# A change to a kernel

A Trainium2 kernel in raw Bass. Each change is traced through the code before it is run; then its result is given, and at the end why.

## The inputs

From the reference program:

~~~python
kernel_name = 'mk_macaron_d1_jaxref_r8_068b1b'
_drawn_inputs = setup_inputs
def setup_inputs(seed: int=0):
    np.random.seed(seed)
    _w = jnp.asarray
    def _L0_attn_setup():
        import jax, jax.numpy as jnp
        import numpy as np
        HEADS = 16
        PHI = (1.0 + np.sqrt(5.0)) / 2.0
        def phi_bias(L):
            pos = jnp.arange(L, dtype=jnp.float32) * PHI % 1.0
            dist = jnp.abs(pos[:, None] - pos[None, :])
            return jnp.log(jnp.exp(-dist) + 1e-08)
        key = jax.random.key(seed)
        k1, k2, k3, k4 = jax.random.split(key, 4)
        B, L, D = (2, 256, 128)
        x = jax.random.normal(k1, (B, L, D), dtype=jnp.float32)
        w_qkv = jax.random.normal(k2, (D, 3 * D), dtype=jnp.float32) * D ** (-0.5)
        w_proj = jax.random.normal(k3, (D, D), dtype=jnp.float32) * D ** (-0.5)
        b_proj = jax.random.normal(k4, (D,), dtype=jnp.float32) * 0.01
        return {'x': x, 'w_qkv': w_qkv, 'w_proj': w_proj, 'b_proj': b_proj}
    _L0_attn_in = _L0_attn_setup()
    def _L0_ffn_setup():
        import jax, jax.numpy as jnp
        import numpy as np
        DIM = 128
        HIDDEN = 512
        E = 8
        B, S = (2, 512)
        key = jax.random.key(seed)
        ks = jax.random.split(key, 8)
        sd = 1.0 / np.sqrt(DIM)
        sh = 1.0 / np.sqrt(HIDDEN)
        return {'x': jax.random.normal(ks[0], (B, S, DIM), dtype=jnp.float32), 'router_w': jax.random.uniform(ks[1], (DIM, E), jnp.float32, -sd, sd), 'router_b': jax.random.uniform(ks[2], (E,), jnp.float32, -sd, sd), 'w1': jax.random.uniform(ks[3], (E, DIM, 2 * HIDDEN), jnp.float32, -sd, sd), 'b1': jax.random.uniform(ks[4], (E, 2 * HIDDEN), jnp.float32, -sd, sd), 'w2': jax.random.uniform(ks[5], (E, HIDDEN, DIM), jnp.float32, -sh, sh), 'b2': jax.random.uniform(ks[6], (E, DIM), jnp.float32, -sh, sh)}
    _L0_ffn_in = _L0_ffn_setup()
    _d = {'L0_attn_x': _L0_attn_in['x'], 'L0_attn_w_qkv': _L0_attn_in['w_qkv'], 'L0_attn_w_proj': _L0_attn_in['w_proj'], 'L0_attn_b_proj': _L0_attn_in['b_proj'], 'L0_ffn_router_w': _L0_ffn_in['router_w'], 'L0_ffn_router_b': _L0_ffn_in['router_b'], 'L0_ffn_w1': _L0_ffn_in['w1'], 'L0_ffn_b1': _L0_ffn_in['b1'], 'L0_ffn_w2': _L0_ffn_in['w2'], 'L0_ffn_b2': _L0_ffn_in['b2']}
    _x0 = _d['L0_attn_x']
    _d['L0_attn_x'] = jax.random.normal(jax.random.fold_in(jax.random.key(seed), 1), (4, 1024, 128), dtype=_x0.dtype)
    del _x0
    return _d
def setup_inputs(seed=0):
    import zlib
    import numpy as np
    out = dict(_drawn_inputs(seed))
    spreads = {}
    factors = {'L0_attn_b_proj': 3.85, 'L0_ffn_b1': 3.219}
    for name, (base, spread) in spreads.items():
        noise = np.random.default_rng([zlib.crc32(name.encode()), seed]).standard_normal(out[name].shape)
        drawn = base * np.exp(spread * noise) if base else spread * noise
        out[name] = jnp.asarray(drawn.astype(out[name].dtype))
    for name, factor in factors.items():
        out[name] = (out[name] * factor).astype(out[name].dtype)
    return out
~~~

## The kernel

This version passes the check below. Parts that the changes do not touch are left out, as marked.

~~~python
from contextlib import ExitStack
import concourse.bass as bass
from concourse import mybir
P = 128
D = 128
B, L = 4, 1024
NTOK = B * L
NT = NTOK // P
HEADS, DH = 16, 8
NHEAD = B * HEADS
E, HID = 8, 512
ET = NT + E - 1
REGION = NTOK + P
SPARE = E - 1
ROW = 2 * D + 1
W1 = 2 * HID + 2 * HID // P
KT = L // P
HALF = 512
# ... lines 19 to 24 left out
SLOTS = 5
PARTS = "mhl", "hml"
STORES = 4
SROWS = 4 * DH
DIMSTEP = HEADS * 2 * L
# ... lines 30 to 36 stand in the diff
ALU = mybir.AluOpType
ACT = mybir.ActivationFunctionType
AX = mybir.AxisListType
F32 = mybir.dt.float32
BF16 = mybir.dt.bfloat16
I32 = mybir.dt.int32
# ... lines 43 to 50 left out
    def sb(self, name, shape, dt=F32):
        return self.ctx.enter_context(self.nc.sbuf_tensor(name, shape, dt))
# ... lines 53 to 56 left out
def scatter_group(nc, pool, d, g, n):
    row = ROW
    for t in range(4 * n, 4 * n + 4):
        pool.indirect_dma_start(
            out=d.sorted[g.turn], out_offset=bass.IndirectOffsetOnAxis(ap=g.pos[:, t:t + 1], axis=0),
            in_=g.rows[:, t * row:(t + 1) * row], in_offset=None).then_inc(g.s_put, 16)
class Plan:
    def __init__(self, m, tag, counts):
        self.cnt, self.pad, self.end, self.step, self.top, self.gap = (
            m.sb(f"{n}_{tag}", [P, E]) for n in ("cnt", "pad", "end", "step", "top", "gap"))
        self.whole = m.sb(f"whole_{tag}", [P, E], I32)
        self.before, self.below = m.sb(f"before_{tag}", [P, ET, E]), m.sb(f"below_{tag}", [P, ET, E])
        self.eidf, self.rows, self.limit = (m.sb(f"{n}_{tag}", [P, ET]) for n in ("eidf", "rows", "limit"))
        self.s_cnt = m.sem(f"s_cnt_{tag}")
        self.counts = counts
def fill_regions(sp, d, turn, done):
    to = bass.AP(tensor=d.sorted[turn].tensor, offset=0, ap=[[ROW, P], [REGION * ROW, E], [1, ROW]])
    rows = bass.AP(tensor=d.padding.tensor, offset=0, ap=[[ROW, P], [P * ROW, E], [1, ROW]])
    sp.dma_start(to, rows).then_inc(done, 16)
def fill_spare(sp, d, turn, done):
    sp.dma_start(d.sorted[turn][E * REGION:, :], d.padding[E * P:, :]).then_inc(done, 16)
def plan_tiles(nc, dve, g, p):
# ... lines 79 to 81 left out
    dve.drain()
    nc.vector.tensor_scalar(p.pad[:], p.cnt[:], float(P - 1), None, ALU.add)
    nc.vector.tensor_scalar(p.top[:], p.cnt[:], -float(P), 0.0, ALU.add, ALU.max)
    dve.drain()
# ... lines 86 to 88 left out
    dve.drain()
# ... lines 90 to 92 left out
    dve.drain()
    nc.vector.tensor_copy(p.pad[:], p.whole[:])
    dve.drain()
    nc.vector.tensor_tensor_scan(p.end[:], g.const[:, C_ONE:C_ONE + E], p.pad[:], 0.0, ALU.mult, ALU.add)
    nc.vector.tensor_scalar(p.step[:], p.pad[:], -1.0, float(REGION), ALU.mult, ALU.add)
    dve.drain()
    nc.vector.tensor_tensor(p.before[:], p.end[:].unsqueeze(1).to_broadcast([P, ET, E]),
                            tile_row.unsqueeze(2).to_broadcast([P, ET, E]), ALU.is_le)
    dve.drain()
    nc.vector.tensor_reduce(p.eidf[:], p.before[:], AX.X, ALU.add)
    nc.vector.tensor_tensor(p.below[:], p.before[:], p.gap[:].unsqueeze(1).to_broadcast([P, ET, E]), ALU.mult)
    dve.drain()
# ... lines 105 to 108 left out
    dve.drain()
    nc.vector.tensor_reduce(p.rows[:], p.before[:], AX.X, ALU.add)
    nc.vector.tensor_scalar(p.limit[:], p.limit[:], p.top[:, 0:1], None, ALU.add)
    dve.drain()
    nc.vector.tensor_tensor(p.rows[:], p.rows[:], tile_row, ALU.add)
    dve.drain()
    nc.vector.tensor_tensor(g.trow[:], p.rows[0:1, :], p.limit[0:1, :], ALU.min)
    nc.vector.tensor_tensor(g.twice[:], p.rows[:], p.limit[:], ALU.subtract)
    dve.drain()
    nc.vector.tensor_scalar(g.twice[:], g.twice[:], g.const[:, C_PART:C_PART + 1], float(NTOK), ALU.is_gt,
                            ALU.mult)
def phase_first(nc, d, g):
    groups = NT // 4
    with ExitStack() as ctx:
# ... lines 123 to 125 left out
        def sb(name, shape, dt=F32):
            return m.sb(f"{name}_first", shape, dt)
        def banks(name):
            return [m.ps(f"{name}{s}_first", [P, HALF]) for s in range(2)]
        stats, mv = sb("stats", [P, 2, 4, 6]), sb("mv", [P, 2, 4, 2])
        var, std, rstd = (sb(n, [P, 2, 4]) for n in ("var", "std", "rstd"))
        xT = sb("xT", [P, 2, HALF])
        psT = banks("psT")
        s_var, s_std, s_xn, s_tp, s_xT, s_used = (
            sem(n) for n in ("var", "std", "xn", "tp", "xT", "used"))
        xn, xt = g.xn, g.xt
        s_src = [sem(f"src{n}") for n in range(groups)]
        psL = banks("psL")
        logit, eq, row = (sb(n, [P, 2, 4, E]) for n in ("logit", "eq", "row"))
        hot, upto = sb("hot", [P, 2, E, 5]), sb("upto", [P, 2, E, 5])
        best, pick, posf = (sb(n, [P, 2, 4]) for n in ("best", "pick", "posf"))
        s_upto, s_rank, s_read, s_pos = sem("upto"), sem("rank"), sem("read"), sem("pos")
# ... lines 143 to 170 left out
        def _(pool):
            pool.wait_ge(g.s_filled["a"], 16)
            for t in range(groups):
                pool.wait_ge(s_pos, t + 1)
# ... lines 175 to 178 left out
        def _(dve):
            def normalise(n):
                s = n % 2
                for j in range(4):
                    last = nc.vector.tensor_scalar(
                        xn[:, 4 * n + j, 0:D], xt[:, 4 * n + j, :],
                        mv[:, s, j, 0:1], rstd[:, s, j:j + 1], ALU.subtract, ALU.mult)
                last.then_inc(s_xn, 1)
            iota = g.const[:, C_IOTA:C_IOTA + E].unsqueeze(1).to_broadcast([P, 4, E])
            for t in range(-2, groups + 1):
                turned, fresh = t + 1, t + 2
                choose = live(t)
                place = live(t - 1)
# ... lines 192 to 197 left out
                if choose:
                    dve.wait_ge(s_used, t + 1)
# ... lines 200 to 202 left out
                if place:
                    dve.wait_ge(s_rank, t)
                    nc.vector.tensor_tensor(row[:, o], hot[:, o, :, 1:5].rearrange("p e j -> p j e"),
                                            psL[o][:, 4 * E:8 * E].rearrange("p (j e) -> p j e", e=E),
                                            ALU.mult).then_inc(s_read, 1)
                dve.drain()
# ... lines 209 to 212 left out
                dve.drain()
                if place:
                    nc.vector.tensor_copy(g.pos[:, 4 * t - 4:4 * t], posf[:, o]).then_inc(s_pos, 1)
# ... lines 216 to 218 left out
                if live(fresh):
                    dve.wait_ge(s_src[fresh], 16)
                    for j in range(4):
                        nc.vector.bn_stats(stats[:, s, j, :], xt[:, 4 * fresh + j, :])
                dve.drain()
# ... lines 224 to 228 left out
                dve.drain()
                if live(fresh):
                    nc.vector.tensor_scalar(var[:, s, :], mv[:, s, :, 1], LN_EPS, None, ALU.add)\
                        .then_inc(s_var, 1)
                if choose:
                    nc.vector.tensor_reduce(pick[:, s], eq[:, s], AX.X, ALU.min)
                    dve.drain()
# ... lines 236 to 239 left out
                    dve.drain()
# ... lines 241 to 244 left out
                if live(fresh):
                    dve.wait_ge(s_std, fresh + 1)
                    nc.vector.reciprocal(rstd[:, s, :], std[:, s, :])
                    dve.drain()
            plan_tiles(nc, dve, g, plan)
        @block.tensor
        def _(pe):
            pe.wait_ge(s_small, 3 * 16)
            def turn(n):
                s = n % 2
                pe.wait_ge(s_xn, n + 1)
                if n >= 2:
                    pe.wait_ge(s_xT, n - 1)
                for j in range(4):
                    last = nc.tensor.transpose(psT[s][:, j * D:(j + 1) * D], xn[:, 4 * n + j, 0:D], g.ident)
                last.then_inc(s_tp, 1)
            def use(n):
                s = n % 2
                pe.wait_ge(s_xT, n + 1)
                if n >= 2:
                    pe.wait_ge(s_read, n - 1)
                for j in range(4):
                    last = nc.tensor.matmul(psL[s][:, j * E:(j + 1) * E], xT[:, s, j * D:(j + 1) * D],
                                            g.wr[:], start=True, stop=True)
                last.then_inc(s_used, 1)
            def rank(n):
                s, at = n % 2, 4 * E
                pe.wait_ge(s_upto, n + 1)
                out = psL[s][:, at:at + 4 * E].rearrange("p (j e) -> p j e", e=E)
                nc.tensor.matmul(out, g.const[:, C_TRI:C_TRI + P],
                                 hot[:, s, :, 1:5].rearrange("p e j -> p j e"), start=True, stop=False)
                nc.tensor.matmul(out, g.const[:, C_ONE:C_ONE + P],
                                 upto[:, s, :, 0:4].rearrange("p e j -> p j e"), start=False,
                                 stop=True).then_inc(s_rank, 1)
                if n == groups - 1:
                    nc.tensor.matmul(psL[1 - s][:, 0:E], g.const[:, C_ONE:C_ONE + P], upto[:, s, :, 4],
                                     start=True, stop=True).then_inc(plan.s_cnt, 1)
# ... lines 282 to 288 left out
        def _(act):
            for t in range(-2, groups + 1):
                n, s = t + 1, (t + 1) % 2
                if live(n):
                    act.wait_ge(s_tp, n + 1)
                    if n >= 2:
                        act.wait_ge(s_used, n - 1)
                    nc.scalar.copy(xT[:, s, :], psT[s][:]).then_inc(s_xT, 1)
                n, s = t + 2, t % 2
                if live(n):
                    act.wait_ge(s_var, n + 1)
                    nc.scalar.activation(std[:, s, :], var[:, s, :], ACT.Sqrt).then_inc(s_std, 1)
def phase_attend(nc, d, g):
    groups = NT // 4
    with ExitStack() as ctx:
# ... lines 304 to 306 left out
        stats, mv = m.sb("stats_attend", [P, 2, 4, 6]), m.sb("mv_attend", [P, 2, 4, 2])
        var, std, rstd = (m.sb(f"{n}_attend", [P, 2, 4]) for n in ("var", "std", "rstd"))
        xn, xT = m.sb("xn_attend", [P, 2, HALF]), m.sb("xT_attend", [P, 2, HALF])
# ... lines 310 to 312 left out
        psT, psV = banks("psT"), banks("psV")
        psQ = [banks(f"psQ{z}") for z in range(2)]
        s_src = [m.sem(f"s_src{n}_attend") for n in range(groups)]
        s_var, s_std, s_xn, s_tp, s_xT = (m.sem(f"s_{n}_attend") for n in ("var", "std", "xn", "tp", "xT"))
# ... lines 317 to 354 left out
        def _(dve):
            nc.vector.tensor_scalar(minus[:], g.ident, -1.0, None, ALU.mult).then_inc(s_prep, 1)
            nc.vector.tensor_scalar(g.wqkv[:, 0:D], g.wqkv[:, 0:D], float(DH) ** -0.5, None, ALU.mult)\
                .then_inc(s_prep, 1)
            for t in range(-2, groups):
                n, s = t + 1, (t + 1) % 2
                if live(n):
                    if n >= 2:
                        dve.wait_ge(s_tp, n - 1)
# ... lines 364 to 369 left out
                if live(n):
# ... lines 371 to 373 left out
                    dve.drain()
                    for j in range(4):
                        nc.vector.bn_aggr(mv[:, s, j, :], stats[:, s, j, :])
                    dve.drain()
                    nc.vector.tensor_scalar(var[:, s, :], mv[:, s, :, 1], LN_EPS, None, ALU.add)\
                        .then_inc(s_var, 1)
# ... lines 380 to 387 left out
                if live(n):
                    dve.wait_ge(s_std, n + 1)
                    nc.vector.reciprocal(rstd[:, s, :], std[:, s, :])
                    dve.drain()
        @block.tensor
        def _(pe):
            pe.wait_ge(s_prep, 2)
            def project(n, z):
                s = n % 2
                if z == 0:
                    pe.wait_ge(s_xT, n + 1)
                if n >= 2:
                    pe.wait_ge(s_lo, 2 * n - 3 + z)
                nc.tensor.matmul(psQ[z][s][:], g.wqkv[:, z * D:(z + 1) * D], xT[:, s, :],
                                 start=True, stop=True).then_inc(s_qk, 1)
            for t in range(-2, groups):
# ... lines 404 to 427 left out
                if live(n):
                    pe.wait_ge(s_xn, n + 1)
                    if n >= 2:
                        pe.wait_ge(s_xT, n - 1)
# ... lines 432 to 434 left out
                    last.then_inc(s_tp, 1)
        @block.scalar
        def _(act):
            for t in range(-2, groups):
                n, s = t + 1, (t + 1) % 2
                if live(n):
                    act.wait_ge(s_tp, n + 1)
                    if n >= 2:
                        act.wait_ge(s_vp, n - 1)
                    nc.scalar.copy(xT[:, s, :], psT[s][:]).then_inc(s_xT, 1)
# ... lines 445 to 449 left out
                if live(n):
                    act.wait_ge(s_var, n + 1)
                    nc.scalar.activation(std[:, s, :], var[:, s, :], ACT.Sqrt).then_inc(s_std, 1)
# ... lines 453 to 461 left out
def phase_experts(nc, d, g, tag):
    to = d.results[tag]
    with ExitStack() as ctx:
# ... lines 465 to 478 left out
        S = {n: m.sem(f"s_{n}{tag}") for n in
             ("xt", "xsT", "w1s", "h", "sig", "hid", "id", "yp", "y", "go")}
# ... lines 481 to 486 left out
        def steps(eng, step):
            for i in range(1 - XBUF, XBUF):
                step(i, i, i, 0)
            with eng.Fori(0, LOOPS) as q:
                for r in range(XBUF, 2 * XBUF):
                    step(q * XBUF + r, r, None, q)
            for i in range(AFTER, T + 1):
                step(i, i, i, 0)
# ... lines 495 to 499 left out
        def _(sp):
            def step(i, r, at, q):
                if live(at, -3):
                    if later(at, -3, XBUF):
                        sp.wait_ge(S["xt"], i)
                        sp.wait_ge(S["id"], i)
                    n = (r + 3) % XBUF
                    row = sp.value_load(g.trow[0:1, bass.ds(i + 3, 1)], min_val=0,
                                        max_val=E * REGION + (SPARE - 1) * P)
                    sp.dma_start(xs[:, n, :], d.sorted[tag][bass.ds(row, P), :]).then_inc(s_xs[n], 16)
            steps(sp, step)
        @block.gpsimd
        def _(pool):
            def step(i, r, at, q):
                if live(at, 1):
                    s = (r + 1) % 2
                    pool.wait_ge(S["y"], i)
                    pool.sem_inc(S["go"], 1)
                    pool.indirect_dma_start(
                        out=to, in_=y[:, s, :], in_offset=None,
                        bounds_check=NTOK - 1, oob_is_err=False,
                        out_offset=bass.IndirectOffsetOnAxis(
                            ap=ids[:, (r + 3) % XBUF:(r + 3) % XBUF + 1], axis=0)).then_inc(s_st[s], 16)
# ... lines 523 to 526 left out
        def _(pe):
            pe.wait_ge(g.s_w, 48)
            def step(i, r, at, q):
# ... lines 530 to 541 left out
                if live(at, -1):
# ... lines 543 to 545 left out
                    nc.tensor.transpose(psX[:, 0:P], xs[:, (r + 1) % XBUF, 0:D], g.ident)\
                        .then_inc(S["xt"], 1)
# ... lines 548 to 559 left out
        def _(dve):
            dve.wait_ge(g.s_w, 48)
            nc.vector.tensor_scalar(g.b2, g.b2, 0.5, None, ALU.mult)
            dve.drain()
            def expert(i):
                return dve.value_load(g.eid[0:1, bass.ds(i, 1)], min_val=0, max_val=E - 1)
            def step(i, r, at, q):
# ... lines 567 to 582 left out
                if live(at, 1):
                    more = xb[:, (r + 3) % XBUF, :]
                    dve.drain()
# ... lines 586 to 606 left out
        def _(act):
            nc.scalar.activation(warm[:], g.const[0:1, 0:1], ACT.Sigmoid)
            def step(i, r, at, q):
                s = r % 2
                if live(at, 0):
                    act.wait_ge(S["h"], 2 * i + 1)
                    if later(at, 0, 2):
                        act.wait_ge(S["hid"], i - 1)
                    for c in range(4):
                        b = 2 * HID + 4 + c
                        last = nc.scalar.activation(sig[:, s, c * P:(c + 1) * P],
                                                    psG[s][:, c * P:(c + 1) * P], ACT.Sigmoid,
                                                    bias=w1s[:, s, b:b + 1])
                    last.then_inc(S["sig"], 1)
                if live(at, -1):
                    act.wait_ge(S["xt"], i + 2)
                    if later(at, -1, 2):
                        act.wait_ge(S["h"], 2 * i)
                    nc.scalar.copy(xsT[:, 1 - s, :], psX[:, 0:P]).then_inc(S["xsT"], 1)
# ... lines 626 to 630 left out
def load_num(sp, d, g, b):
    sums = d.sums.rearrange("(b h) e t -> b h e t", h=HEADS)
    sp.dma_start(g.num[:, b % 2, :], sums[b, :, 0:DH, :]).then_inc(g.s_num_in[b], 16)
# ... lines 634 to 637 left out
def load_rec(sp, d, g, b):
    sp.wait_ge(g.s_rec_out[b], 16)
    each = bass.AP(tensor=d.rec.tensor, offset=b * (HEADS * L), ap=[[L, HEADS], [0, DH], [1, L]])
    sp.dma_start(g.each[:, b % 2, :], each).then_inc(g.s_each[b], 16)
def store_parts(sp, d, g, n, z):
    for slot, parts in (((0, "mhl"), (3, "h")), ((0, "hml"), (3, "hm")))[z]:
        first = g.part[:, n, z, PARTS[z].index(parts), :]
        src = bass.AP(tensor=first.tensor, offset=first.offset,
                      ap=[list(first.ap[0]), [HALF, len(parts)], [1, HALF]])
        to = bass.AP(tensor=d.qk.tensor,
                     offset=n // 2 * BATCHSTEP + slot * SLOTSTEP + z * L + n % 2 * HALF,
                     ap=[[2 * L, P], [SLOTSTEP, len(parts)], [1, HALF]])
        sp.dma_start(to, src).then_inc(g.s_out[n % 2], 16)
def load_max_parts(sp, d, g, head, batch, b):
    at = head * (2 * L) + batch * (BATCHSTEP - DIMSTEP)
    for u in range(4):
        q, k = u // 2 * HALF, L + u % 2 * HALF
        src = bass.AP(tensor=d.qk.tensor, offset=at + q, ap=[[DIMSTEP, SROWS], [k - q, 2], [1, HALF]])
        sp.dma_start(g.maxop[b][32 * u:32 * u + SROWS, :, :], src).then_inc(g.s_mop[b], 16)
def load_parts(sp, d, g, head, batch, b):
    at = head * (2 * L) + batch * (BATCHSTEP - DIMSTEP)
# ... lines 659 to 662 left out
def phase_attention_last(nc, d, g):
    with ExitStack() as ctx:
# ... lines 665 to 673 left out
        osum = [m.sb(f"osum{s}", [P, HALF]) for s in range(2)]
        psS = [m.ps(f"psS{s}", [P, 2, HALF]) for s in range(2)]
        psE = [m.ps(f"psE{s}", [P, HALF]) for s in range(3)]
        psV = m.ps("psV", [P, HALF])
# ... lines 678 to 681 left out
        s_t, s_exp = m.sem("s_t"), m.sem("s_exp")
        s_diag, s_vst = m.sem("s_diag"), m.sem("s_vst")
        s_pv, s_ev = m.sem("s_pv"), m.sem("s_ev")
        s_os = g.s_os
# ... lines 686 to 695 stand in the diff
        pickhead = g.const[:, C_DIAG:C_DIAG + KT * P]
        psO, psT = psS[0][:, 0, :], psS[0][:, 1, :]
        psD = psE[0:2]
        s_aT_last = m.sem("s_aT_late")
        s_pick, s_spread = m.sem("s_pick"), m.sem("s_spread")
        warm = m.sb("warm_last", [1, 1])
        psL = [psS[1][:, n, :] for n in range(2)]
        s_aT, s_o, s_x, s_var, s_std, s_rs, s_xn, s_tp, s_xT = (
            m.sem(f"s_{n}_last") for n in ("aT", "o", "x", "var", "std", "rs", "xn", "tp", "xT"))
        s_used, s_upto, s_rank, s_read, s_pos = (
            m.sem(f"s_{n}_last") for n in ("used", "upto", "rank", "read", "pos"))
        plan = Plan(m, "last", psL[groups % 2])
        block = ctx.enter_context(nc.Block(no_gpsimd_drain=True))
        N = NHEAD
# ... lines 710 to 713 left out
        def steps(eng, step, lo, hi):
            for i in range(lo, NBUF):
                step(i, i, i, 0)
            with eng.Fori(0, N // NBUF - 2) as q:
                for k in range(NBUF, 2 * NBUF):
                    step(q * NBUF + k, k, None, q)
            for i in range(N - NBUF, hi):
                step(i, i, i, 0)
        def live(at, head):
            return at is None or 0 <= at + head < N
        def later(at, head, n):
            return at is None or at + head >= n
        def filled(q, r, head):
            return q + (r + head) // NBUF + 1
        def is_group(n):
            return 0 <= n < groups
# ... lines 730 to 732 left out
        def _(sp):
            def step(i, r, at, q):
# ... lines 735 to 785 left out
            sp.wait_ge(s_diag, 2 * N)
            sp.dma_start(pickhead, d.pickhead).then_inc(s_pick, 16)
            for s in range(2):
                sp.wait_ge(s_os[s], 16 * (N // 2))
# ... lines 790 to 796 left out
        def _(pe):
            pe.wait_ge(s_init, 16 * 2 * NBUF)
            def step(i, r, at, q):
                def weigh(kt):
                    b = r % NBUF
                    for half in range(2):
                        n = 2 * kt + half
                        turn = 16 * b + n
# ... lines 805 to 807 left out
                        if later(at, 0, 1) or n >= BANK_AGE[turn]:
                            pe.wait_ge(s_exp, 16 * i + n + 1 - BANK_AGE[turn])
# ... lines 810 to 847 left out
                for p in range(4):
# ... lines 849 to 853 left out
                    if live(at, 0):
                        weigh(2 * p + 1)
                    if live(at, -1):
                        gather(p)
# ... lines 858 to 867 stand in the diff
                    pe.wait_ge(s_x, n)
                for j in range(4):
                    last = nc.tensor.matmul(psO[:, j * D:(j + 1) * D], aT[:, n % 2, j * D:(j + 1) * D],
                                            g.wproj[:], start=True, stop=True)
                last.then_inc(s_o, 1)
            def turn(n):
                pe.wait_ge(s_xn, n + 1)
                if n >= 1:
                    pe.wait_ge(s_xT, n)
                for j in range(4):
                    last = nc.tensor.transpose(psT[:, j * D:(j + 1) * D], xn[:, 4 * n + j, 0:D], g.ident)
                last.then_inc(s_tp, 1)
            def use(n):
                s = n % 2
                pe.wait_ge(s_xT, n + 1)
                if n >= 2:
                    pe.wait_ge(s_read, n - 1)
                for j in range(4):
                    last = nc.tensor.matmul(psL[s][:, j * E:(j + 1) * E], xT[:, s, j * D:(j + 1) * D],
                                            g.wr[:], start=True, stop=True)
                last.then_inc(s_used, 1)
            def rank(n):
                s, at = n % 2, 4 * E
                pe.wait_ge(s_upto, n + 1)
                out = psL[s][:, at:at + 4 * E].rearrange("p (j e) -> p j e", e=E)
                nc.tensor.matmul(out, g.const[:, C_TRI:C_TRI + P],
                                 hot[:, s, :, 1:5].rearrange("p e j -> p j e"), start=True, stop=False)
                nc.tensor.matmul(out, g.const[:, C_ONE:C_ONE + P],
                                 upto[:, s, :, 0:4].rearrange("p e j -> p j e"), start=False,
                                 stop=True).then_inc(s_rank, 1)
                if n == groups - 1:
# ... lines 899 to 916 stand in the diff
                    pe.wait_ge(g.s_rec, B)
                    pe.wait_ge(s_pick, 16)
                    pe.wait_ge(s_exp, 16 * N)
                for j in range(4):
                    k = 4 * s + j
                    last = nc.tensor.matmul(psD[s][:, j * P:(j + 1) * P], pickhead[:, k * P:(k + 1) * P],
# ... lines 923 to 939 stand in the diff
            for s in range(2):
                nc.vector.memset(vst[s][:, :, DH:VW], 1.0).then_inc(s_one, 1)
            for s in range(2):
                nc.vector.memset(mpart[s][:, 2:4, :], 0.0).then_inc(s_one, 1)
            def step(i, r, at, q):
                for n in range(KT):
                    if at == N - 4 and n in (3, 5):
                        reciprocals(n // 2 - 1)
                    if at == N - 3 and n == 5:
                        reciprocals(2)
                    if n == 2 and live(at, 1):
                        dve.wait_ge(s_mp, i + 2)
                        if later(at, 1, 2):
                            dve.wait_ge(s_mr[(r + 3) % NBUF], 64 * filled(q, r, -1))
                        nc.vector.transpose(mrow[(r + 1) % 2][:],
                                            mpart[(r + 1) % 2][:].rearrange("p a t -> p (a t)"))\
                            .then_inc(s_mt, 1)
                    if live(at, 2):
                        qt = ORDER[n]
                        dve.wait_ge(s_s, 8 * (i + 2) + n + 1)
                        if n == 0 and later(at, 2, 2):
                            dve.wait_ge(s_mp, i + 1)
                        nc.vector.tensor_reduce(nmax[r % 2][:, qt:qt + 1], psS[n % 2][:], AX.XY, ALU.max,
                                                negate=True).then_inc(s_max, 1)
            def reciprocals(b):
                dve.wait_ge(g.s_den_in[b], 16)
                if b >= 2:
# ... lines 967 to 1076 stand in the diff
            def step(i, r, at, q):
                for n in range(16):
                    if live(at, 0):
                        act.wait_ge(s_t, 16 * i + n + 1)
                        if n == 0 and later(at, 0, 2):
# ... lines 1082 to 1086 left out
                        lo = kt * PBLK + half * HALF
                        nc.scalar.activation(prob[r % 2][:, lo:lo + HALF], psE[BANK[16 * (r % NBUF) + n]][:],
# ... lines 1089 to 1095 left out
                    if at is not None and n % 4 == 3:
                        between(at, n // 4)
            def turned(n):
                s = n % 2
                act.wait_ge(s_tp, n + 1)
                if n >= 2:
# ... lines 1102 to 1114 stand in the diff
                                                bias=less[:, s, j:j + 1], scale=rstd[:, s, j:j + 1])
# ... lines 1116 to 1123 stand in the diff
        def _(pool):
            pool.wait_ge(s_one, 5)
            nc.gpsimd.memset(none[:], 0.0)
            pool.drain()
            diag = g.const[:, C_DIAG:C_DIAG + KT * P].rearrange("p (k q) -> p k q", q=P)
            def step(i, r, at, q):
                if live(at, 1):
# ... lines 1131 to 1136 left out
                    nc.gpsimd.tensor_tensor(mp[:, 0, :], nm[:], none[:], ALU.add)
                    pool.drain()
                    nc.gpsimd.tensor_tensor(mp[:, 1, :], nm[:], mp[:, 0, :], ALU.subtract).then_inc(s_mp, 1)
                if live(at, 0):
                    if not live(at, 1):
                        pool.wait_ge(s_pv, i - 1)
# ... lines 1143 to 1148 stand in the diff
                        nc.gpsimd.tensor_tensor(dst, dst, diag[:, 4 * h:4 * h + 4, :],
                                                ALU.mult).then_inc(s_diag, 1)
                        if at is not None:
                            ahead(at, h)
# ... lines 1153 to 1163 stand in the diff
                return bass.AP(tensor=full.tensor, offset=full.offset + 4 * h * (PBLK + P),
                               ap=[list(full.ap[0]), [PBLK + P, 4], [1, P]])
            def divide(n):
                b, c = n // 2, slice(n % 2 * HALF, (n % 2 + 1) * HALF)
                if n % 2 == 0:
                    pool.wait_ge(g.s_num_in[b], 16)
                    pool.wait_ge(g.s_each[b], 16)
                if n >= 2:
                    pool.wait_ge(s_o, n - 1)
# ... lines 1173 to 1179 stand in the diff
                pool.wait_ge(s_pos, t + 1)
                scatter_group(nc, pool, d, g, t)
            pool.wait_ge(g.s_put, 16 * NT)
class Names:
    pass
def build(nc, ins, out):
# ... lines 1186 to 1188 left out
    d.sorted = {turn: nc.dram_tensor(f"sorted_{turn}", (E * REGION + SPARE * P, ROW), F32,
                                     kind="Internal").ap() for turn in "ab"}
# ... lines 1191 to 1193 left out
    d.rec = nc.dram_tensor("reciprocals", (B, HEADS, L), F32, kind="Internal").ap()
    d.qk = nc.dram_tensor("qk_parts", (B, SLOTS, DH, HEADS, 2, L), BF16, kind="Internal").ap()
    with ExitStack() as ctx:
        m = Mem(nc, ctx)
        g.rows = m.sb("rows", [P, NT * ROW])
        g.xn = g.rows[:].rearrange("p (t r) -> p t r", r=ROW)
        g.xt = g.xn[:, :, D + 1:]
# ... lines 1201 to 1208 left out
        g.s_filled = {turn: m.sem(f"s_filled_{turn}") for turn in "ab"}
        g.s_spare = {turn: m.sem(f"s_spare_{turn}") for turn in "ab"}
        g.pos = m.sb("pos", [P, NT], I32)
        g.eid = m.sb("eid", [1, ET], I32)
        g.trow = m.sb("trow", [1, ET], I32)
        g.twice = m.sb("twice", [P, ET])
        def experts(tag):
            g.s_w, g.s_put = m.sem(f"s_w{tag}"), m.sem(f"s_put{tag}")
            g.turn = tag
# ... lines 1218 to 1225 left out
        with ExitStack() as actx:
            am = Mem(nc, actx)
            g.num, g.den = am.sb("num", [P, 2, L]), am.sb("den", [P, 2, P])
            g.each, g.rec = am.sb("each", [P, 2, L]), am.sb("rec", [P, 2, P])
            g.s_num_in, g.s_den_in, g.s_rec_out, g.s_each = (
                [am.sem(f"s_{n}{b}") for b in range(B)] for n in ("num_in", "den_in", "rec_out", "each"))
# ... lines 1232 to 1247 left out
def kernel(L0_attn_x, L0_attn_w_qkv, L0_attn_w_proj, L0_attn_b_proj, L0_ffn_router_w, L0_ffn_router_b,
# ... lines 1249 to 1255 left out
    pos = (np.arange(L, dtype=np.float32) * phi) % np.float32(1.0)
# ... lines 1257 to 1324 left out
~~~

## The check

Each version is built for the chip and then run in the instruction-level simulator with its race detector on. The run must end, and the outputs must be finite and agree with the reference within bounds. A version can fail by a data race, a semaphore race, a deadlock, NaN or inf, wrong values, a read of memory that it has not written, or a refusal by the build. The simulator fills memory that was never written with NaN and refuses most reads of bytes that still belong to an earlier tile.

## Change 1, to the kernel above

~~~diff
--- before.py
+++ after.py
@@ -30,7 +30,7 @@
 SLOTSTEP = DH * DIMSTEP
 BATCHSTEP = SLOTS * SLOTSTEP
 PBLK = L
-LEAD = 2
+LEAD = 3
 XBUF = 4
 NBUF = 4
 LN_EPS = 1e-5
@@ -686,10 +686,10 @@
         groups = NT // 4
         xn, xt = g.xn, g.xt
         aT, xT = m.sb("aT", [P, 2, HALF]), m.sb("xT_last", [P, 2, HALF])
-        stats, mv = m.sb("stats_last", [P, 2, 4, 6]), m.sb("mv_last", [P, 2, 4, 2])
-        var, std, rstd, less = (m.sb(f"{n}_last", [P, 2, 4]) for n in ("var", "std", "rstd", "less"))
-        half_var, root = m.sb("half_var", [P, 4]), m.sb("root", [P, 4])
-        bits = m.sb("bits", [P, 4], I32)
+        stats, mv = m.sb("stats_last", [P, 4, 4, 6]), m.sb("mv_last", [P, 4, 4, 2])
+        var, std, rstd, less = (m.sb(f"{n}_last", [P, 4, 4]) for n in ("var", "std", "rstd", "less"))
+        half_var, root = m.sb("half_var", [P, LEAD, 4]), m.sb("root", [P, LEAD, 4])
+        bits = m.sb("bits", [P, LEAD, 4], I32)
         logit, eq, row = (m.sb(f"{n}_last", [P, 2, 4, E]) for n in ("logit", "eq", "row"))
         hot, upto = m.sb("hot_last", [P, 2, E, 5]), m.sb("upto_last", [P, 2, E, 5])
         best, pick, posf = (m.sb(f"{n}_last", [P, 2, 4]) for n in ("best", "pick", "posf"))
@@ -858,10 +858,10 @@
                     if at is not None:
                         between(at, p)
             def project(n):
-                if n < groups - 2:
+                if n < groups - 3:
                     pe.wait_ge(s_aT, n + 1)
                 else:
-                    pe.wait_ge(s_aT_last, n - (groups - 2) + 1)
+                    pe.wait_ge(s_aT_last, n - (groups - 3) + 1)
                 if n == 0:
                     pe.wait_ge(s_max, 8 * N)
                 if n >= 1:
@@ -899,18 +899,28 @@
                     nc.tensor.matmul(psL[1 - s][:, 0:E], g.const[:, C_ONE:C_ONE + P], upto[:, s, :, 4],
                                      start=True, stop=True).then_inc(plan.s_cnt, 1)
             def between(at, p):
+                if (at, p) == (N - 3, 3):
+                    project(0)
                 if (at, p) == (N - 2, 0):
-                    project(0)
-                if (at, p) == (N - 2, 2):
                     project(1)
+                if (at, p) == (N - 2, 1):
+                    project(2)
                 if (at, p) == (N - 1, 0):
                     turn(0)
                 if (at, p) == (N - 1, 1):
-                    project(2)
+                    use(0)
+                    turn(1)
                 if (at, p) == (N - 1, 2):
-                    use(0)
+                    rank(0)
                 if (at, p) == (N - 1, 3):
-                    turn(1)
+                    use(1)
+                if (at, p) == (N, 0):
+                    turn(2)
+                if (at, p) == (N, 1):
+                    rank(1)
+                    project(3)
+                if (at, p) == (N, 2):
+                    use(2)
             def spread(n):
                 s = n % 2
                 if n == groups - 2:
@@ -923,17 +933,28 @@
                                             g.rec[:, (B - 1) % 2, :], start=True, stop=True)
                 last.then_inc(s_spread, 1)
             steps(pe, step, -2, N + 1)
-            for t in range(0, groups):
-                if is_group(t + 1) and t + 1 >= LEAD:
-                    turn(t + 1)
-                if t == 3:
-                    spread(groups - 2)
-                    spread(groups - 1)
-                if is_group(t + 3):
-                    project(t + 3)
-                if is_group(t + 1):
-                    use(t + 1)
-                rank(t)
+            rank(2)
+            project(4)
+            turn(3)
+            use(3)
+            project(5)
+            rank(3)
+            turn(4)
+            use(4)
+            spread(6)
+            spread(7)
+            rank(4)
+            turn(5)
+            use(5)
+            project(6)
+            rank(5)
+            project(7)
+            turn(6)
+            use(6)
+            turn(7)
+            rank(6)
+            use(7)
+            rank(7)
         @block.vector
         def _(dve):
             nc.vector.memset(psV[:], 0.0).then_inc(s_one, 1)
@@ -967,110 +988,153 @@
                     dve.wait_ge(g.s_rec_out[b - 2], 16)
                 nc.vector.reciprocal(g.rec[:, b % 2, :], g.den[:, b % 2, :]).then_inc(g.s_rec, 1)
             def divide_last(n):
-                if n % 2 == 0:
-                    dve.wait_ge(g.s_num_in[B - 1], 16)
+                b, c = n // 2, slice(n % 2 * HALF, (n % 2 + 1) * HALF)
+                dve.wait_ge(g.s_num_in[b], 16)
                 dve.wait_ge(s_o, n - 1)
-                dve.wait_ge(s_spread, n % 2 + 1)
-                nc.vector.tensor_tensor(aT[:, n % 2, :], g.num[:, (B - 1) % 2, n % 2 * HALF:(n % 2 + 1) * HALF],
-                                        psD[n % 2][:], ALU.mult).then_inc(s_aT_last, 1)
+                if b < B - 1:
+                    dve.wait_ge(g.s_each[b], 16)
+                    each = g.each[:, b % 2, c]
+                else:
+                    dve.wait_ge(s_spread, n % 2 + 1)
+                    each = psD[n % 2][:]
+                nc.vector.tensor_tensor(aT[:, n % 2, :], g.num[:, b % 2, c], each, ALU.mult)\
+                    .then_inc(s_aT_last, 1)
             def new_x(n):
                 dve.wait_ge(s_o, n + 1)
                 nc.vector.tensor_tensor(
                     xt[:, 4 * n:4 * n + 4, :], psO.rearrange("p (j d) -> p j d", d=D),
                     xt[:, 4 * n:4 * n + 4, :], ALU.add).then_inc(s_x, 1)
             def normalise(n):
-                s = n % 2
+                s = n % 4
                 for j in range(4):
                     last = nc.vector.tensor_scalar(
                         xn[:, 4 * n + j, 0:D], xt[:, 4 * n + j, :],
                         mv[:, s, j, 0:1], rstd[:, s, j:j + 1], ALU.subtract, ALU.mult)
                 last.then_inc(s_xn, 1)
-            def inverse_root(s):
-                nc.vector.tensor_scalar(bits[:], var[:, s, :].bitcast(I32), 1, None, ALU.logical_shift_right)
-                nc.vector.tensor_scalar(half_var[:], var[:, s, :], -0.5, None, ALU.mult)
+            def inverse_roots():
+                first, of = rstd[:, 0:LEAD, :], var[:, 0:LEAD, :]
+                nc.vector.tensor_scalar(bits[:], of.bitcast(I32), 1, None, ALU.logical_shift_right)
+                nc.vector.tensor_scalar(half_var[:], of, -0.5, None, ALU.mult)
                 dve.drain()
-                nc.vector.tensor_scalar(rstd[:, s, :].bitcast(I32), bits[:], -1.0, float(0x5f3759df),
+                nc.vector.tensor_scalar(first.bitcast(I32), bits[:], -1.0, float(0x5f3759df),
                                         ALU.mult, ALU.add)
                 for _ in range(3):
                     dve.drain()
-                    nc.vector.tensor_tensor(root[:], rstd[:, s, :], rstd[:, s, :], ALU.mult)
+                    nc.vector.tensor_tensor(root[:], first, first, ALU.mult)
                     dve.drain()
                     nc.vector.tensor_tensor(root[:], root[:], half_var[:], ALU.mult)
                     dve.drain()
-                    nc.vector.scalar_tensor_tensor(out=rstd[:, s, :], in0=root[:], scalar=1.5,
-                                                   in1=rstd[:, s, :], op0=ALU.add, op1=ALU.mult)
+                    nc.vector.scalar_tensor_tensor(out=first, in0=root[:], scalar=1.5,
+                                                   in1=first, op0=ALU.add, op1=ALU.mult)
                 dve.drain()
-            steps(dve, step, -2, N - 1)
             iota = g.const[:, C_IOTA:C_IOTA + E].unsqueeze(1).to_broadcast([P, 4, E])
-            for t in range(-2, groups + 1):
-                turned, fresh, ahead = t + 1, t + 2, t + 3
-                choose = is_group(t)
-                place = is_group(t - 1)
-                s, o = t % 2, (t + 1) % 2
-                if is_group(turned) and turned < LEAD:
-                    normalise(turned)
-                if choose:
-                    dve.wait_ge(s_used, t + 1)
+            def statistics(n):
+                for j in range(4):
+                    nc.vector.bn_stats(stats[:, n % 4, j, :], xt[:, 4 * n + j, :])
+            def moments(n):
+                for j in range(4):
+                    nc.vector.bn_aggr(mv[:, n % 4, j, :], stats[:, n % 4, j, :])
+            def variance(n):
+                nc.vector.tensor_scalar(var[:, n % 4, :], mv[:, n % 4, :, 1], LN_EPS, None, ALU.add)\
+                    .then_inc(s_var, 1)
+            def turn_of(choose=None, place=None, fresh=None):
+                if choose is not None:
+                    s, o = choose % 2, (choose + 1) % 2
+                    dve.wait_ge(s_used, choose + 1)
                     nc.vector.tensor_tensor(
                         logit[:, s], psL[s][:, 0:4 * E].rearrange("p (j e) -> p j e", e=E),
                         g.br[:].unsqueeze(1).to_broadcast([P, 4, E]), ALU.add)
-                dve.drain()
-                if choose:
+                    dve.drain()
                     nc.vector.tensor_reduce(best[:, s], logit[:, s], AX.X, ALU.max)
-                if is_group(fresh):
+                if fresh is not None:
                     new_x(fresh)
                 dve.drain()
-                if groups - 2 <= ahead < groups:
-                    divide_last(ahead)
-                if choose:
+                if choose is not None:
                     nc.vector.tensor_tensor(eq[:, s], logit[:, s],
                                             best[:, s].unsqueeze(2).to_broadcast([P, 4, E]), ALU.is_equal)
-                if is_group(fresh):
-                    for j in range(4):
-                        nc.vector.bn_stats(stats[:, s, j, :], xt[:, 4 * fresh + j, :])
-                if place:
-                    dve.wait_ge(s_rank, t)
-                    nc.vector.tensor_tensor(row[:, o], hot[:, o, :, 1:5].rearrange("p e j -> p j e"),
-                                            psL[o][:, 4 * E:8 * E].rearrange("p (j e) -> p j e", e=E),
+                if fresh is not None:
+                    statistics(fresh)
+                if place is not None:
+                    w = place % 2
+                    dve.wait_ge(s_rank, place + 1)
+                    nc.vector.tensor_tensor(row[:, w], hot[:, w, :, 1:5].rearrange("p e j -> p j e"),
+                                            psL[w][:, 4 * E:8 * E].rearrange("p (j e) -> p j e", e=E),
                                             ALU.mult).then_inc(s_read, 1)
                 dve.drain()
-                if place:
-                    nc.vector.tensor_reduce(posf[:, o], row[:, o], AX.X, ALU.add)
-                if choose:
+                if place is not None:
+                    nc.vector.tensor_reduce(posf[:, w], row[:, w], AX.X, ALU.add)
+                if choose is not None:
                     nc.vector.tensor_tensor(eq[:, s], eq[:, s], iota, ALU.mult)
-                if is_group(fresh):
-                    for j in range(4):
-                        nc.vector.bn_aggr(mv[:, s, j, :], stats[:, s, j, :])
+                if fresh is not None:
+                    moments(fresh)
                 dve.drain()
-                if is_group(fresh):
-                    nc.vector.tensor_scalar(var[:, s, :], mv[:, s, :, 1], LN_EPS, None, ALU.add)\
-                        .then_inc(s_var, 1)
-                if place:
-                    nc.vector.tensor_copy(g.pos[:, 4 * t - 4:4 * t], posf[:, o]).then_inc(s_pos, 1)
-                if choose:
+                if place is not None:
+                    nc.vector.tensor_copy(g.pos[:, 4 * place:4 * place + 4], posf[:, w]).then_inc(s_pos, 1)
+                if fresh is not None:
+                    variance(fresh)
+                if choose is not None:
                     nc.vector.tensor_reduce(pick[:, s], eq[:, s], AX.X, ALU.min)
                     dve.drain()
                     nc.vector.tensor_tensor(hot[:, s, :, 1:5].rearrange("p e j -> p j e"), iota,
                                             pick[:, s].unsqueeze(2).to_broadcast([P, 4, E]), ALU.is_equal)
-                    nc.vector.tensor_copy(hot[:, s, :, 0], upto[:, o, :, 4] if t else
+                    nc.vector.tensor_copy(hot[:, s, :, 0], upto[:, o, :, 4] if choose else
                                           g.const[:, C_BASE:C_BASE + E])
                     dve.drain()
                     nc.vector.tensor_tensor_scan(
                         upto[:, s].rearrange("p e j -> p (e j)"), g.const[:, C_CARRY:C_CARRY + 5 * E],
                         hot[:, s].rearrange("p e j -> p (e j)"), 0.0, ALU.mult, ALU.add)\
                         .then_inc(s_upto, 1)
-                if ahead == groups - 3:
-                    reciprocals(B - 1)
-                if is_group(fresh) and fresh < LEAD:
+                if fresh is not None:
+                    v = fresh % 4
+                    dve.wait_ge(s_std, fresh + 1 - LEAD)
+                    nc.vector.reciprocal(rstd[:, v, :], std[:, v, :])
                     dve.drain()
-                    inverse_root(s)
-                elif is_group(fresh):
-                    dve.wait_ge(s_std, fresh + 1 - LEAD)
-                    nc.vector.reciprocal(rstd[:, s, :], std[:, s, :])
-                    dve.drain()
-                    nc.vector.scalar_tensor_tensor(out=less[:, s, :], in0=mv[:, s, :, 0], scalar=-1.0,
-                                                   in1=rstd[:, s, :], op0=ALU.mult, op1=ALU.mult)\
+                    nc.vector.scalar_tensor_tensor(out=less[:, v, :], in0=mv[:, v, :, 0], scalar=-1.0,
+                                                   in1=rstd[:, v, :], op0=ALU.mult, op1=ALU.mult)\
                         .then_inc(s_rs, 1)
+                dve.drain()
+            steps(dve, step, -2, N - 2)
+            new_x(0)
+            step(N - 2, 2, N - 2, 0)
+            statistics(0)
+            for n in range(1, LEAD):
+                new_x(n)
+                dve.drain()
+                statistics(n)
+            dve.drain()
+            for n in range(LEAD):
+                moments(n)
+            dve.drain()
+            for n in range(LEAD):
+                variance(n)
+            dve.drain()
+            inverse_roots()
+            normalise(0)
+            normalise(1)
+            dve.wait_ge(s_tp, 1)
+            nc.vector.tensor_copy(xT[:, 0, :], psT).then_inc(s_xT, 1)
+            normalise(2)
+            turn_of(choose=0)
+            turn_of(place=0)
+            turn_of(choose=1)
+            turn_of(place=1)
+            turn_of(fresh=3)
+            divide_last(5)
+            turn_of(choose=2)
+            turn_of(place=2, fresh=4)
+            turn_of(choose=3, fresh=5)
+            turn_of(place=3)
+            turn_of(choose=4)
+            reciprocals(3)
+            turn_of(place=4)
+            divide_last(6)
+            divide_last(7)
+            turn_of(choose=5)
+            turn_of(place=5, fresh=6)
+            turn_of(fresh=7)
+            turn_of(choose=6)
+            turn_of(place=6, choose=7)
+            turn_of(place=7)
             plan_tiles(nc, dve, g, plan)
         @block.scalar
         def _(act):
@@ -1102,13 +1166,17 @@
                     act.wait_ge(s_used, n - 1)
                 nc.scalar.copy(xT[:, s, :], psT).then_inc(s_xT, 1)
             def between(at, p):
-                if (at, p) == (N - 1, 1):
-                    turned(0)
+                if (at, p) == (N - 1, 2):
+                    turned(1)
                 if (at, p) == (N, 3):
-                    turned(1)
+                    turned(2)
                     nc.scalar.activation(warm[:], g.const[0:1, 0:1], ACT.Sqrt)
+                    deviation(LEAD)
+            def deviation(n):
+                act.wait_ge(s_var, n + 1)
+                nc.scalar.activation(std[:, n % 4, :], var[:, n % 4, :], ACT.Sqrt).then_inc(s_std, 1)
             def normalise(n):
-                s = n % 2
+                s = n % 4
                 act.wait_ge(s_rs, n + 1 - LEAD)
                 for j in range(4):
                     last = nc.scalar.activation(xn[:, 4 * n + j, 0:D], xt[:, 4 * n + j, :], ACT.Identity,
@@ -1116,8 +1184,8 @@
                 last.then_inc(s_xn, 1)
             steps(act, step, -1, 66)
             for n in range(LEAD, groups):
-                act.wait_ge(s_var, n + 1)
-                nc.scalar.activation(std[:, n % 2, :], var[:, n % 2, :], ACT.Sqrt).then_inc(s_std, 1)
+                if n > LEAD:
+                    deviation(n)
                 normalise(n)
                 turned(n)
         @block.gpsimd
@@ -1143,6 +1211,8 @@
                     nc.gpsimd.tensor_copy(
                         vst[r % 2][:, :, 0:DH].unsqueeze(1),
                         g.v[:, bass.ds(i, 1), :, :]).then_inc(s_vst, 1)
+                    if at == N - 2:
+                        divide(2)
                     for h in range(2):
                         pool.wait_ge(s_exp, 16 * i + 8 * (h + 1))
                         dst = diag_blocks(prob[r % 2], h)
@@ -1153,11 +1223,9 @@
             def ahead(at, h):
                 if at == N - 3:
                     divide(h)
-                if (at, h) == (N - 2, 1):
-                    divide(2)
+                if (at, h) == (N - 2, 0):
+                    divide(3)
                 if (at, h) == (N - 1, 0):
-                    divide(3)
-                if (at, h) == (N - 1, 1):
                     divide(4)
             def diag_blocks(pr, h):
                 full = pr[:, 0:P]
@@ -1173,7 +1241,6 @@
                 nc.gpsimd.tensor_tensor(aT[:, n % 2, :], g.num[:, b % 2, c], g.each[:, b % 2, c], ALU.mult)\
                     .then_inc(s_aT, 1)
             steps(pool, step, -1, 64)
-            divide(5)
             pool.wait_ge(g.s_filled["b"], 16)
             pool.wait_ge(g.s_spare["b"], 16)
             for t in range(groups):
~~~

### Trace

1. Hunks in order.
- `LEAD` 2→3.
- `stats`, `mv`, `var`, `std`, `rstd`, `less` grow to 4 slots. `half_var`, `root`, `bits` become `[P, LEAD, 4]`.
- PE `project` switches to `s_aT_last` at n ≥ 5.
- PE `between` and the tail become an explicit list over `psO`, `psT`, `psL`, `psD`.
- DVE: `divide_last` takes n = 5..7; `inverse_roots` covers three groups at once; `turn_of` replaces the loop; `steps` stops at N-2, and `step(N - 2, 2, N - 2, 0)` is called by hand after `new_x(0)`; DVE copies `psT` to `xT[:, 0, :]`.
- ACT: `turned(1)` at (63,2); `turned(2)` and `deviation(3)` at (64,3).
- Pool: `divide(2)` before the diag loop of step 62, `divide(3)` at (62,0), `divide(4)` at (63,0), `divide(5)` removed.

2. Shapes. `var[:, 0:LEAD, :]` is [P,3,4], which matches `bits`, `half_var` and `root`. Slot n%4 returns at n+4: DVE writes `rstd[3]` for group 7 after `s_std` ≥ 5, and by then PE has waited for `s_xn` 4 in `turn(3)`, so the ACT read of slot 3 for group 3 is finished. Growth is under 1 KiB per partition.

3. Early `project(0)` at (61,3): does it overwrite live scores? It waits `s_max` ≥ 512, the last reduction of head 63, which DVE issues in step 61. It also waits `s_aT` ≥ 1, from Pool's `divide(0)` at (61,0), which needs `s_exp` ≥ 984. Those eight exponentials come from weighings issued before p = 3. No cycle shows.

4. aT slots. `divide(2)` writes slot 0 after `s_o` ≥ 1, `divide(3)` slot 1 after 2, and `divide(4)` slot 0 after 3. DVE's `divide_last(5)` waits `s_o` ≥ 4, 6 waits 5, and 7 waits 6. Each is the project that last read that slot. PE asks `s_aT` for at most 5 and `s_aT_last` for 1..3, which match the writers' counts.

5. Semaphores with two writers. `s_xT` gets 1 from the DVE copy and 2 from ACT's `turned(1)`. PE's `turn(1)` waits `s_xT` ≥ 1 before its `s_tp` reaches 2, which ACT needs, so the increments are ordered. `s_xn` gets 1..3 from DVE and 4 from ACT after `s_rs` ≥ 1, which follows `normalise(2)` and drains. Ordered too.

6. Does the explicit list deadlock? First trips: PE (63,0) `turn(0)`, DVE copy, (63,1) `use(0)` and `turn(1)`, DVE `choose=0`, (63,2) `rank(0)`, ACT `turned(1)`, (63,3) `use(1)`. Then (64,1) `rank(1)` and `project(3)` feed `turn_of(fresh=3)`, and `deviation(3)` on ACT supplies its `s_std` 1.
Middle: `choose=3, fresh=5` issues the scan for `rank(3)` before it waits `s_std` ≥ 3. PE can therefore reach `turn(4)`, ACT `turned(4)`, then `deviation(5)`. `reciprocals(3)` precedes `place=4`, and PE's spreads precede `rank(4)`, so that pair is consistent.
Last: `project(7)`, `turn(6)`, `use(6)`, `turn(7)`, `rank(6)`, `use(7)`, `rank(7)` against `fresh=7`, `choose=6`, `place=6, choose=7`, `place=7`. `use(7)` needs `s_read` ≥ 6, met by `place=5`. No cycle among printed lines; the ACT evacuation lines are left out.

7. PSUM banks. `psO` and `psT` are the two banks of `psS[0]`, guarded by `s_x` and `s_xT`. `use(n)` on `psL[n%2]` waits `s_read` ≥ n-1, after `place` n-2. The count matmul writes `psL[0]` after `s_upto` ≥ 8; that scan is behind drains following the `place=6` read. Closed.

8. hot and upto slots. `choose=n` always comes after `place=n-2`, which waited `s_rank` n-1, so PE has finished reading the old contents. Closed.

9. The hand-written `step(N - 2, 2, N - 2, 0)`. In `steps` the tail passes r = i = 62. There `filled(0, 62, -1)` = 61//4 + 1 = 16, so the wait would be `s_mr[1]` ≥ 1024. With r = 2 it is 1//4 + 1 = 1, so ≥ 64, met since head 1. Can the transpose overwrite `mrow[1]` while head 61's row is still being sent? `new_x(0)` just before waits `s_o` ≥ 1, which follows PE's weighing of head 61. Whether that weighing waited for head 61's rows is in left-out lines, so this weak wait stays undecided.

10. Same-engine order around that call:
`new_x(0)` writes `xt[:, 0:4, :]` on DVE;
`step(N - 2, 2, N - 2, 0)`;
`statistics(0)` runs `bn_stats` on `xt[:, 0:4]`.
Does the step hold a drain? Its body is printed whole. At i = 62 `live(at, 2)` is false, no `reciprocals` condition matches, and at n = 2 it issues two waits and one `transpose`. It contains no `dve.drain()`.

11. Does a wait do the drain's work? `new_x(0)` increments `s_x`, which PE's `project(1)` takes, giving `s_o` 2. DVE first waits for `s_o` ≥ 2 in `new_x(1)`, which comes after `statistics(0)`. `s_mp` ≥ 64 comes from Pool's parts of head 63, which need nothing from `s_x`; `s_mr[1]` ≥ 64 is old. So no chain leads from the completion of `new_x(0)` to the `bn_stats` reads. The Trainium skill on VectorE says the pipeline drain between ops does not make a same-engine read-after-write safe; its measurement does find that one intervening op removes the stale read, and the transpose is one. That is a timing observation, though, not a completion wait.

12. The contrast: `for n in range(1, LEAD)` has `dve.drain()` between `new_x(n)` and `statistics(n)`, and `turn_of` has one too. The replaced loop also drained between them. Only group 0 lost it.

13. Weighing. The counts, shapes and banks agree, and no deadlock shows in printed lines. The unordered write and read of group 0's `xt` is present on every schedule; it hurts if the detector demands a drain or semaphore between dependent DVE instructions, as the kernel's drains suggest. The weak `s_mr` wait points to the same class. The forecast is a data race, with a pass left possible if the intervening transpose is accepted as separation.

Verdict before the run: it fails with a data race (chance of passing: 24 in 100).

### Result

The version failed with a data race.

~~~text
RaceCondition: Single-core race (core 0)
READ(rows) without proper synchronization with prior op WRITE(rows) which is DVE instruction #1243, but this READ is only synchronized with DVE instructions through #1242.
Prior Instruction I-5748 : DVE TensorTensor wait:S[s_o_last]>=1 out=[dt.float32@rows_set+129:[[8224, 128], [257, 4], [1, 128]]] in=[dt.float32@psS0_set:[[1024, 128], [1, 512]], dt.float32@rows_set+129:[[8224, 128], [257, 4], [1, 128]]] op=AluOpType.add  update:S[s_x_last]++1
Current Instruction I-5752 : DVE BNStats out=[dt.float32@stats_last_set:[[96, 128], [1, 6]]] in=[dt.float32@rows_set+129:[[8224, 128], [1, 128]]] 
~~~

## Trying a fix

Steps 10 and 11 found it: WRITE #1243, I-5748, is `new_x(0)`, and the READ, I-5752, is `statistics(0)`, synchronized only through #1242. A drain directly before `statistics(0)` closes it. Step 9's weak `s_mr` wait regains its old count through r = `N - 2`.

~~~diff
--- before.py
+++ after.py
@@ -1096,5 +1096,6 @@
             steps(dve, step, -2, N - 2)
             new_x(0)
-            step(N - 2, 2, N - 2, 0)
+            step(N - 2, N - 2, N - 2, 0)
+            dve.drain()
             statistics(0)
             for n in range(1, LEAD):
~~~

The drain completes `new_x(0)` and the transpose before any `bn_stats` reads `xt`. With r = 62 the slots stay the same, and the `s_mr[1]` wait returns to 1024, which sixteen heads of 64 supply; the replaced loop asked for the same count ahead of its own `new_x`. A new deadlock is therefore unlikely. The remaining risk is a second fault in the early projections, the moved divisions or the left-out waits, which this early stop may have hidden. Chance of passing: 80 in 100.

The patched version passed the check.

The run confirms that the drain and the index edit together pass; the patched version was not run on a chip. The drain cures the fault; directly after `new_x(0)` it would serve too. The edit of r had no run of its own, so its need is not proven. The forecast's "the replaced loop asked for the same count" is wrong: `steps(dve, step, -2, N - 1)` asked, ahead of that loop.

## Why change 1 failed

The deciding rule comes from the message: a later DVE read needs synchronization with the earlier DVE write, program order notwithstanding. Before the change, the `dve.drain()` behind `new_x(fresh)` in the loop gave it to group 0 as well.

Chip harm is unclear: the measurement cited in step 11, where one intervening op removed the stale read, was made on other ops.

The trace in hindsight. The verdict before the run was right, by the reported cause. Steps 10 to 12 decided it, and they hold. Step 9's recount holds: 61//4 + 1 = 16 gives 1024, while r = 2 gives 64. It rested on left-out lines and stays undecided: the patched version restores the 1024, so its pass does not say whether 64 would do. Step 11's claim about `s_mp` partly rests on left-out Pool lines. Step 13's doubt whether the intervening transpose counts as separation is settled for the checker: it does not.

To carry over. When a loop is unrolled into explicit calls, check that each dependent pair of VectorE operations keeps a drain or completion wait between them; an unrelated operation placed between does not satisfy this checker.
